# A change to a kernel

A Trainium2 kernel in raw Bass. Each change is traced through the code before it is run; then its result is given, and at the end why.

## The inputs

The reference program's inputs, by name, type and shape:

~~~text
x: float32 [4, 256, 128]
ctx_1024: float32 [4, 1601, 128]
mask_Bx1xSxS2_ff0: float32 [4, 1, 256, 1601]
L0_xattn_Wq: float32 [128, 128]
L0_xattn_bq: float32 [128]
L0_xattn_Wk: float32 [128, 128]
L0_xattn_bk: float32 [128]
L0_xattn_Wv: float32 [128, 128]
L0_xattn_bv: float32 [128]
L0_xattn_Wo: float32 [128, 128]
L0_xattn_bo: float32 [128]
L0_ffn_Wp: float32 [128, 128]
L0_ffn_sim_matrix: float32 [8, 128]
L0_ffn_temperature: float32 []
L0_ffn_W1: float32 [8, 128, 512]
L0_ffn_b1: float32 [8, 512]
L0_ffn_W2: float32 [8, 512, 128]
L0_ffn_b2: float32 [8, 128]
~~~

## The kernel

This version passes the check below. Parts that the changes do not touch are left out, as marked.

~~~python
from contextlib import ExitStack
import concourse.bass as bass
from concourse import mybir
ALU = mybir.AluOpType
ACT = mybir.ActivationFunctionType
AX_X = mybir.AxisListType.X
F32 = mybir.dt.float32
BF16 = mybir.dt.bfloat16
U32 = mybir.dt.uint32
P = 128
LN_EPS = 1e-5
L2_EPS = 1e-12
MASK_SCALE = -1e9
SUM_FLOOR = 1e-36
# ... lines 15 to 20 stand in the diff
    KV = ctx_kv.shape[1]
    E, _, F = W1.shape
    H = 16
    HD = D // H
    HG = 4
# ... lines 26 to 29 left out
    NCH = -(-KV // P)
    KEYS = [min(P, KV - c * P) for c in range(NCH)]
    SLOTS = HG * NCH
    TT = S // P
    NT = B * TT
    FC = F // P
    EF = E * FC
    GW = D + E
    INV_SQRT_D = float(D) ** -0.5
    BANK = 512
    NK4 = -(-NCH // 4)
    NM2 = -(-NCH // 2)
    MB = 3
    before = [("bias", 0, 0)] + [("ctxT", 0, i) for i in range(NK4)] + [("kT", 0, i) for i in range(NK4)] + \
        [("xnT0", 0, i) for i in range(NT // 4)] + [("q", 0, i) for i in range(B * S // BANK)] + \
        [("shift", 0, 0)] + [("v", 0, i) for i in range(NK4)] + [("maskT", 0, i) for i in range(MB)]
# ... lines 46 to 64 stand in the diff
        def psum(name, shape):
            return ctx.enter_context(nc.psum_tensor(name, shape, F32))
        xs = sb("xs", [P, NT, D])
        ctx_nat = sb("ctx_nat", [P, NCH, D])
        mask_nat = sb("mask_nat", [P, MB, TT, 2 * P])
        maskT = sb("maskT", [P, NCH, S])
        ctxT = sb("ctxT", [P, KV])
        kT = sb("kT", [P, KV])
# ... lines 73 to 75 left out
        qstack = sb("qstack", [KROWS, B, PAIRS, 2, S], BF16)
        vals = sb("vals", [P, NCH, H, HD + 1])
        masked = sb("masked", [P, 2, 4 * S])
        probs = sb("probs", [P, 2, 4 * S])
        w1 = sb("w1", [P, E, F])
        w2 = sb("w2", [P, EF, D])
        wq, wk, wv, wp = (sb(n, [P, D]) for n in ("wq", "wk", "wv", "wp"))
        wo = sb("wo", [P, D])
        bv_all, bo_all = sb("bv_all", [P, D]), sb("bo_all", [P, D])
        bias_rows = sb("bias_rows", [EF + 2, D])
        bias_cols = sb("bias_cols", [P, EF + 2])
        b2_rows = sb("b2_rows", [E, D])
        sim_rows = sb("sim_rows", [E, D])
        simT = sb("simT", [P, E])
        tiny = sb("tiny", [P, 16])
# ... lines 91 to 96 left out
        iota8 = sb("iota8", [P, E])
# ... lines 98 to 101 left out
        qs = sb("qs", [P, B * S])
        kmax = sb("kmax", [P, 1])
        ub = sb("ub", [P, S])
        shift = sb("shift", [H, S])
        shift_part = [sb(f"shift_part{i}", [H, S], BF16) for i in range(PARTS)]
        osum = sb("osum", [P, S])
        onat = sb("onat", [P, TT, H, HD])
        onT = sb("onT", [P, S])
        xn2 = sb("xn2", [P, TT, D])
        xn2T = sb("xn2T", [P, S])
        graw = sb("graw", [P, TT, E])
        gsc = sb("gsc", [P, TT, E])
        sumsq = sb("sumsq", [P, TT])
        rnorm = sb("rnorm", [P, TT])
        junk = sb("junk", [P, D])
        top = sb("top", [P, TT, 8])
        topi = sb("topi", [P, TT, 8], U32)
        topf = sb("topf", [P, TT, 8])
        diff = sb("diff", [P, TT])
# ... lines 121 to 123 left out
        comb = sb("comb", [P, TT, E])
        hot = sb("hot", [P, E])
        combT = sb("combT", [E, S])
# ... lines 127 to 131 left out
        hid = sb("hid", [P, HALF * FC, S])
# ... lines 133 to 144 left out
        ffn = [psum(f"ffn{i}", [P, BANK]) for i in range(2)]
# ... lines 146 to 152 left out
        def attempt(ctx, exact):
            steps = list(before)
            at_slot = {(b, slot): [] for b in range(B) for slot in range(SLOTS)}
            for b in range(B):
                own = {(kind, b + rel, part) for _, kind, rel, part in first_batch} if b == 0 else set()
                planned = (first_batch if b == 0 else []) + [s for s in during if (s[1], b + s[2], s[3]) not in own]
                if exact:
                    planned = [(0 if s[1] == "maskT" and s[2] == 0 else s[0],) + s[1:] for s in planned]
                for slot, kind, rel, part in sorted(planned):
                    if 0 <= b + rel < B and (kind, b + rel, part) not in before:
                        at_slot[b, slot].append((len(steps), kind, b + rel, part))
                        steps.append((kind, b + rel, part))
            first_after = len(steps)
            steps += after
            number = {s: n for n, s in enumerate(steps)}
            by_scalar = [sum(k in BY_SCALAR for k, _, _ in steps[:n + 1]) for n in range(len(steps))]
            by_vector = [n + 1 - by_scalar[n] for n in range(len(steps))]
            def sem(name):
                return ctx.enter_context(nc.semaphore(name + ("_exact" if exact else "")))
            x_in, w_in, ctx_in, w1_in, w2_in = (sem(n) for n in ("x_in", "w_in", "ctx_in", "w1_in", "w2_in"))
# ... lines 173 to 199 left out
            xn2_ready = sem("xn2_ready")
            sq_done = sem("sq_done")
            sq_pool = sem("sq_pool")
            rnorm_ready = sem("rnorm_ready")
            diff_ready = sem("diff_ready")
# ... lines 205 to 212 stand in the diff
            fine_ready = sem("fine_ready")
            top_scored, top_masked = sem("top_scored"), sem("top_masked")
# ... lines 215 to 220 stand in the diff
            def _(sp):
                def load_ctx(b):
                    full = (NCH - 1) * P
                    if b > 0:
                        sp.wait_ge(misc_full, number["ctxT", b - 1, NK4 - 1] + 1)
# ... lines 226 to 236 left out
                def stack_keys(b, hg):
                    sp.wait_ge(ksplit_done, b + 1)
                    if b > 0:
                        sp.wait_ge(scored, (b - 1) * SLOTS + (hg + 1) * NCH)
                    for pair in (2 * hg, 2 * hg + 1):
                        for t, (kp, _) in enumerate(TERMS):
# ... lines 243 to 262 left out
                for b in range(B):
                    if b == 0:
                        sp.dma_start(w1[:, :, :], W1.rearrange("e d f -> d e f")).then_inc(w1_in, 16)
                        for hg in range(HG):
                            sp.wait_ge(qs_in[hg], 16 * 2 * len(TERMS))
                        sp.dma_start(w2[:, :, :], W2.rearrange("e (c p) d -> p (e c) d", p=P)).then_inc(w2_in, 16)
# ... lines 269 to 277 left out
                    if b > 0:
                        sp.wait_ge(result_ready, b)
                        sp.dma_start(out[b - 1].rearrange("(t p) d -> p t d", p=P),
                                     xs[:, (b - 1) * TT:b * TT, :]).then_inc(out_done, 16)
                sp.wait_ge(result_ready, B)
                sp.dma_start(out[B - 1].rearrange("(t p) d -> p t d", p=P), xs[:, (B - 1) * TT:, :]).then_inc(out_done, 16)
                sp.wait_ge(out_done, 16 * B)
            @block.gpsimd
            def _(pool):
                chain = [0]
                def link(ins):
                    chain[0] += 1
                    ins.then_inc(pool_step, 1)
                    pool.wait_ge(pool_step, chain[0])
# ... lines 292 to 303 left out
                nc.gpsimd.iota(iota8[:, :], pattern=[[1, E]], base=0, channel_multiplier=0,
# ... lines 305 to 307 left out
                def split_keys(b):
                    pool.wait_ge(act_took, by_scalar[number["kT", b, NK4 - 1]])
                    if b > 0:
                        pool.wait_ge(ks_in[HG - 1], 16 * 2 * len(TERMS) * b)
                    link(nc.gpsimd.tensor_copy(kpart[0][:, :], kT[:, :]))
                    pool.wait_ge(kstat_done, b + 1)
                    link(nc.gpsimd.tensor_tensor(kT[:, :], kT[:, :], kpart[0][:, :], ALU.subtract))
                    link(nc.gpsimd.tensor_copy(kpart[1][:, :], kT[:, :]))
                    nc.gpsimd.tensor_tensor(kpart[2][:, :], kT[:, :], kpart[1][:, :],
                                            ALU.subtract).then_inc(ksplit_done, 1)
                pool.wait_ge(qhalf_ready, 2 * PARTS)
                for hg in range(HG):
                    for pair in (2 * hg, 2 * hg + 1):
                        for t, (_, qp) in enumerate(TERMS):
# ... lines 322 to 324 left out
                nc.gpsimd.tensor_tensor(tiny[0:E, 3:4], tiny[0:E, 2:3], minus_half[0:E, 0:1],
                                        ALU.pow).then_inc(rsim_ready, 1)
                for b in range(B + 1):
# ... lines 328 to 331 left out
                    if b > 0:
                        pool.wait_ge(sq_pool, b + 1)
                        nc.gpsimd.tensor_tensor(rnorm[:, :], sumsq[:, :], minus_half[:, 0:TT],
                                                ALU.pow).then_inc(rnorm_ready, 1)
                    if b + 1 < B:
# ... lines 337 to 351 stand in the diff
                        if steps[m][0] in BY_SCALAR:
                            pe.wait_ge(act_took, by_scalar[m])
                        else:
                            pe.wait_ge(dve_took, by_vector[m])
                    misc = bank_of(n)
                    last = None
                    if kind == "bias":
# ... lines 359 to 361 left out
                    elif kind == "xnT0":
                        pe.wait_ge(xn1_ready, 4 * (i + 1))
                        for j in range(4):
                            c = 4 * i + j
                            last = nc.tensor.transpose(misc[:, j * P:(j + 1) * P], xn1[:, c * D:(c + 1) * D], ident[:, :])
                    elif kind == "q":
# ... lines 368 to 371 left out
                    elif kind == "ctxT":
                        pe.wait_ge(ctx_in, 32 * (b + 1))
                        for j, c in enumerate(range(4 * i, min(4 * i + 4, NCH))):
                            k = KEYS[c]
                            last = nc.tensor.transpose(misc[:, j * P:j * P + k], ctx_nat[0:k, c, :], ident[0:k, 0:k])
                    elif kind == "kT":
                        pe.wait_ge(act_took, by_scalar[number["ctxT", b, NK4 - 1]])
                        k0, k1 = i * BANK, min((i + 1) * BANK, KV)
                        last = nc.tensor.matmul(misc[:, 0:k1 - k0], wk[:, :], ctxT[:, k0:k1], start=True, stop=True)
                    elif kind == "v":
                        if b == 0:
                            pe.wait_ge(w_in, 16 * 8)
                        pe.wait_ge(act_took, by_scalar[number["ctxT", b, NK4 - 1]])
                        for j, c in enumerate(range(4 * i, min(4 * i + 4, NCH))):
                            k = KEYS[c]
                            last = nc.tensor.matmul(misc[0:k, j * P:(j + 1) * P], ctxT[:, c * P:c * P + k], wv[:, :],
                                                    start=True, stop=True)
                    elif kind == "maskT":
                        n4 = b * NM2 + i
                        pe.wait_ge(mask_in[n4 % MB], 16 * (n4 // MB + 1))
                        for j, c in enumerate(range(2 * i, min(2 * i + 2, NCH))):
                            k = KEYS[c]
                            for t in range(TT):
                                at = j * S + t * P
                                last = nc.tensor.transpose(misc[0:k, at:at + P], mask_nat[:, n4 % MB, t, j * P:j * P + k],
                                                           ident[:, :])
                    elif kind == "shift":
                        pe.wait_ge(ub_ready, b + 1)
                        last = nc.tensor.matmul(misc[0:H, 0:S], negblk[:, :], ub[:, :], start=True, stop=True)
                    elif kind == "simT":
                        pe.wait_ge(sn_ready, 1)
                        last = nc.tensor.transpose(misc[:, 0:E], sim_rows[:, :], ident[0:E, 0:E])
                    elif kind == "WpT":
                        last = nc.tensor.transpose(misc[:, 0:D], wp[:, :], ident[:, :])
                    elif kind == "WpSim":
# ... lines 407 to 415 left out
                    elif kind == "onT":
                        pe.wait_ge(dve_took, by_vector[number["oT", b, HG - 1]])
# ... lines 418 to 429 left out
                    elif kind == "gate":
                        pe.wait_ge(dve_took, by_vector[number["xnT", b, 0]])
# ... lines 432 to 438 left out
                    elif kind == "b2":
                        pe.wait_ge(dve_took, by_vector[number["combT", b, 0]])
                        for t in range(TT):
                            last = nc.tensor.matmul(misc[:, t * D:(t + 1) * D], combT[:, t * P:(t + 1) * P],
# ... lines 443 to 459 left out
                def scores(b, hg, ch):
                    g = b * SLOTS + hg * NCH + ch
# ... lines 462 to 488 left out
                def values(g):
                    b, hg, ch = g // SLOTS, g % SLOTS // NCH, g % NCH
                    if ch == 0 and g > 0:
                        pe.wait_ge(pv_taken, g // NCH)
                    pe.wait_ge(exp_done, g + 1)
                    k = KEYS[ch]
                    for j in range(4):
                        last = nc.tensor.matmul(pv[32 * j:32 * j + HD + 1, 0:S], vals[0:k, ch, 4 * hg + j, :],
# ... lines 497 to 525 stand in the diff
                pe.wait_ge(act_took, by_scalar[len(before) - 1])
                pe.wait_ge(dve_took, by_vector[len(before) - 1])
                for b in range(B):
                    for slot in range(SLOTS):
                        g = b * SLOTS + slot
                        for step in at_slot[b, slot]:
                            misc_step(*step)
                        if exact and slot % NCH == 0:
                            largest(b, slot // NCH)
# ... lines 535 to 556 stand in the diff
                    misc = bank_of(n)
                    if kind in BY_SCALAR:
                        act.wait_ge(misc_full, n + 1)
                    if kind == "ctxT":
                        if b > 0 and i == 0:
                            act.wait_ge(misc_full, number["v", b - 1, NK4 - 1] + 1)
                        k0, k1 = i * BANK, min((i + 1) * BANK, KV)
                        nc.scalar.activation(ctxT[:, k0:k1], misc[:, 0:k1 - k0], ACT.Copy).then_inc(act_took, 1)
                    elif kind == "kT":
                        if b > 0 and i == 0:
                            act.wait_ge(ksplit_done, b)
                        elif b == 0 and i == 0:
                            act.wait_ge(dve_took, 1)
                        k0, k1 = i * BANK, min((i + 1) * BANK, KV)
                        nc.scalar.activation(kT[:, k0:k1], misc[:, 0:k1 - k0], ACT.Identity,
                                             bias=bias_cols[:, EF + 1:EF + 2]).then_inc(act_took, 1)
                    elif kind == "maskT":
                        c0, c1 = 2 * i, min(2 * i + 2, NCH)
                        if b > 0:
                            act.wait_ge(masked_done, b * SLOTS - NCH + c1)
                        k = KEYS[c1 - 1]
                        nc.scalar.activation(maskT[0:k, c0:c1, :].rearrange("p c s -> p (c s)"),
                                             misc[0:k, 0:(c1 - c0) * S], ACT.Copy, scale=MASK_SCALE).then_inc(act_took, 1)
                    elif kind == "onT":
                        nc.scalar.activation(onT[:, :], misc[:, 0:S], ACT.Copy).then_inc(act_took, 1)
                    elif kind == "gate":
                        act.wait_ge(misc_full, n + 1)
                        for t in range(TT):
                            nc.scalar.activation(junk[:, :], misc[:, t * GW:t * GW + D], ACT.Square,
                                                 accum_out=sumsq[:, t:t + 1]).then_inc(sq_done, 1)
                            act.wait_ge(sq_done, b * TT + t + 1)
                def weigh(b):
                    act.wait_ge(diff_ready, b + 1)
                    nc.scalar.activation(ediff[:, :], diff[:, :], ACT.Exp).then_inc(ediff_ready, 1)
                def exps(g):
                    k = KEYS[g % NCH]
                    act.wait_ge(masked_done, g + 1)
# ... lines 594 to 611 stand in the diff
                                 (b2_rows[:, :], b2), (sim_rows[:, :], sim), (wp[:, :], Wp), (wo[:, :], Wo),
                                 (tiny[:, 0:1], bass.AP(temp.tensor, temp.offset, [[0, P], [1, 1]]))):
                    act.dma_start(dst, src).then_inc(w_in, 16)
                for n, (kind, b, i) in enumerate(before):
                    misc_step(n, kind, b, i)
                    if kind == "kT" and i == NK4 - 1:
                        act.wait_ge(act_took, by_scalar[n])
                        nc.scalar.activation(kpart[0][:, :], kT[:, :], ACT.Copy).then_inc(kcopy_done, 1)
                    if kind == "q" and i == B * S // BANK - 1:
                        act.wait_ge(qsplit_done, 1)
                        for part in range(PARTS):
                            for a in range(2):
                                nc.scalar.activation(qhalf[part][:, :, a, :],
                                                     qpart[part].rearrange("p (b s) -> p b s", b=B), ACT.Copy,
                                                     scale=half[:, a:a + 1]).then_inc(qhalf_ready, 1)
                    if kind == "shift":
                        act.wait_ge(krest_done, 1)
                        nc.scalar.activation(kpart[1][:, :], kT[:, :], ACT.Copy).then_inc(kcopy_done, 1)
                for b in range(B):
                    for slot in range(SLOTS):
                        for step in at_slot[b, slot]:
# ... lines 633 to 648 stand in the diff
                def link(ins):
                    chain[0] += 1
                    ins.then_inc(dve_step, 1)
                    dve.wait_ge(dve_step, chain[0])
                def moments_of(tile, n):
                    link(nc.vector.bn_stats(stats[:, n, :], tile))
                    link(nc.vector.bn_aggr(moments[:, n, :], stats[:, n, :]))
                def split_keys_first():
                    dve.wait_ge(kcopy_done, 1)
                    dve.wait_ge(kstat_done, 1)
                    nc.vector.tensor_tensor(kT[:, :], kT[:, :], kpart[0][:, :], ALU.subtract).then_inc(krest_done, 1)
                    bound(0)
                    dve.wait_ge(kcopy_done, 2)
                    nc.vector.tensor_tensor(kpart[2][:, :], kT[:, :], kpart[1][:, :],
                                            ALU.subtract).then_inc(ksplit_done, 1)
                def key_extremes(b):
                    dve.wait_ge(act_took, by_scalar[number["kT", b, NK4 - 1]])
                    nc.vector.tensor_reduce(kmax[:, :], kT[:, :], AX_X, ALU.max,
                                            apply_absolute_value=True).then_inc(kstat_done, 1)
                def bound(b):
                    dve.wait_ge(kstat_done, b + 1)
                    link(nc.vector.tensor_scalar(ub[:, :], qs[:, b * S:(b + 1) * S], kmax[:, :], None, ALU.mult))
                    nc.vector.scalar_tensor_tensor(out=ub[:, :], in0=ub[:, :], scalar=-1.0, in1=ub[:, :],
                                                   op0=ALU.mult, op1=ALU.max).then_inc(ub_ready, 1)
                def misc_step(n, kind, b, i):
# ... lines 674 to 681 left out
                    elif kind == "bias":
                        nc.vector.tensor_copy(bias_cols[:, :], misc[:, 0:EF + 2]).then_inc(dve_took, 1)
                    elif kind == "xnT0":
                        nc.vector.tensor_copy(xn1T[:, i * BANK:(i + 1) * BANK], misc[:, :]).then_inc(dve_took, 1)
                    elif kind == "q":
# ... lines 687 to 689 left out
                        nc.vector.tensor_scalar(qs[:, sl], misc[:, :], bias_cols[:, EF:EF + 1], INV_SQRT_D, ALU.add,
                                                ALU.mult).then_inc(dve_took, 1)
                        if i == B * S // BANK - 1:
                            dve.wait_ge(dve_took, by_vector[n])
                            link(nc.vector.tensor_copy(qpart[0], qs[:, :]))
                            link(nc.vector.tensor_tensor(qrest, qs[:, :], qpart[0], ALU.subtract))
                            link(nc.vector.tensor_copy(qpart[1], qrest))
                            nc.vector.tensor_tensor(qpart[2], qrest, qpart[1], ALU.subtract).then_inc(qsplit_done, 1)
                    elif kind == "v":
# ... lines 699 to 702 left out
                        bvv = bass.AP(bvv.tensor, bvv.offset, [list(bvv.ap[0]), [0, w]] + [list(d) for d in bvv.ap[1:]])
                        nc.vector.tensor_tensor(vals[0:k, c0:c1, :, 0:HD],
                                                misc[0:k, 0:w * D].rearrange("p (c h d) -> p c h d", c=w, d=HD),
                                                bvv, ALU.add).then_inc(dve_took, 1)
                    elif kind == "shift":
                        if b > 0:
                            dve.wait_ge(shift_in, 16 * PARTS * b)
                        if exact:
                            nc.vector.memset(shift[:, :], 0.0).then_inc(dve_took, 1)
                        else:
                            nc.vector.tensor_copy(shift[:, :], misc[0:H, 0:S]).then_inc(dve_took, 1)
                        dve.wait_ge(dve_took, by_vector[n])
                        link(nc.vector.tensor_copy(shift_part[0][:, :], shift[:, :]))
                        link(nc.vector.tensor_tensor(shift[:, :], shift[:, :], shift_part[0][:, :], ALU.subtract))
                        link(nc.vector.tensor_copy(shift_part[1][:, :], shift[:, :]))
                        nc.vector.tensor_tensor(shift_part[2][:, :], shift[:, :], shift_part[1][:, :],
                                                ALU.subtract).then_inc(shift_ready, 1)
                    elif kind == "simT":
                        nc.vector.tensor_copy(simT[:, :], misc[:, 0:E]).then_inc(dve_took, 1)
                    elif kind == "WpT":
                        nc.vector.tensor_copy(wg[:, 0:D], misc[:, 0:D]).then_inc(dve_took, 1)
                    elif kind == "WpSim":
                        nc.vector.tensor_copy(wg[:, D:GW], misc[:, 0:E]).then_inc(dve_took, 1)
                    elif kind == "oT":
                        o = misc[:, 0:S].rearrange("p (t r) -> p t r", r=32)
# ... lines 728 to 733 left out
                        r = bass.AP(inv.tensor, inv.offset, [list(d) for d in inv.ap] + [[0, HD]])
                        nc.vector.tensor_tensor(onat[:, :, 4 * i:4 * i + 4, :],
                                                misc[:, 0:S].rearrange("p (t j r) -> p t j r", t=TT, r=32)[:, :, :, 0:HD],
                                                r, ALU.mult).then_inc(dve_took, 1)
                    elif kind == "wo":
                        at = slice(b * TT, (b + 1) * TT)
                        nc.vector.tensor_tensor(xs[:, at, :], xs[:, at, :],
                                                misc[:, 0:TT * D].rearrange("p (t d) -> p t d", t=TT),
                                                ALU.add).then_inc(dve_took, 1)
                        dve.wait_ge(dve_took, by_vector[n])
                        for t in range(TT):
                            moments_of(xs[:, b * TT + t, :], t)
                        nc.vector.tensor_scalar(var_eps[:, 0:TT], moments[:, 0:TT, 1], LN_EPS, None,
                                                ALU.add).then_inc(ve_ready, 1)
                    elif kind == "xnT":
                        nc.vector.tensor_copy(xn2T[:, :], misc[:, 0:S]).then_inc(dve_took, 1)
                    elif kind == "gate":
                        dve.wait_ge(sq_done, TT * (b + 1))
                        nc.vector.tensor_copy(graw[:, :, :], misc[:, 0:TT * GW].rearrange(
                            "p (t g) -> p t g", t=TT)[:, :, D:GW]).then_inc(dve_took, 1)
                        nc.vector.tensor_scalar(sumsq[:, :], sumsq[:, :], L2_EPS ** 2, None, ALU.max).then_inc(sq_pool, 1)
                    elif kind == "combT":
# ... lines 756 to 761 stand in the diff
                def normalise(b):
                    dve.wait_ge(rstd_ready, b + 2)
                    for t in range(TT):
                        last = nc.vector.tensor_scalar(xn2[:, t, :], xs[:, b * TT + t, :], moments[:, t, 0:1],
                                                       rstd[:, t:t + 1], ALU.subtract, ALU.mult)
# ... lines 767 to 781 stand in the diff
                    link(nc.vector.reciprocal(p1[:, :], den[:, :]))
                    link(nc.vector.tensor_tensor(p2[:, :], ediff[:, :], p1[:, :], ALU.mult))
                    for t in range(TT):
                        link(nc.vector.tensor_scalar(hot[:, :], iota8[:, :], topf[:, t, 0:1], p1[:, t:t + 1],
                                                     ALU.is_equal, ALU.mult))
                        link(nc.vector.tensor_scalar(comb[:, t, :], iota8[:, :], topf[:, t, 1:2], p2[:, t:t + 1],
                                                     ALU.is_equal, ALU.mult))
                        link(nc.vector.tensor_tensor(comb[:, t, :], comb[:, t, :], hot[:, :], ALU.add))
                    dve.sem_inc(comb_ready, 1)
                def norm_sim():
                    link(nc.vector.reciprocal(tiny[:, 1:2], tiny[:, 0:1]))
                    link(nc.vector.tensor_tensor(junk[0:E, :], sim_rows[:, :], sim_rows[:, :], ALU.mult))
                    link(nc.vector.tensor_reduce(tiny[0:E, 4:5], junk[0:E, :], AX_X, ALU.add))
                    nc.vector.tensor_scalar(tiny[0:E, 2:3], tiny[0:E, 4:5], L2_EPS ** 2, None,
                                            ALU.max).then_inc(sq_pool, 1)
                    bov = bass.AP(bo_all[:, :].tensor, bo_all[:, :].offset,
                                  [list(bo_all[:, :].ap[0]), [0, NT], [1, D]])
                    dve.wait_ge(xn1_ready, NT)
                    link(nc.vector.tensor_tensor(xs[:, :, :], xs[:, :, :], bov, ALU.add))
                def scale_sim():
                    dve.wait_ge(rsim_ready, 1)
                    nc.vector.tensor_scalar(sim_rows[:, :], sim_rows[:, :], tiny[0:E, 3:4], None,
                                            ALU.mult).then_inc(sn_ready, 1)
                def masked_scores(scores, half_, ch):
                    k = KEYS[ch]
                    m = maskT[0:k, ch, :]
                    m4 = bass.AP(m.tensor, m.offset, [list(m.ap[0]), [0, 4], list(m.ap[1])])
                    return nc.vector.tensor_tensor(masked[0:k, half_, :].rearrange("p (h s) -> p h s", h=4),
                                                   scores[0:k, :].rearrange("p (h s) -> p h s", h=4), m4, ALU.add)
# ... lines 811 to 816 left out
                def add_mask(g):
                    b, ch = g // SLOTS, g % NCH
                    k = KEYS[ch]
                    dve.wait_ge(scored, g + 1)
                    if g % SLOTS < NCH:
# ... lines 822 to 825 left out
                    if exact:
                        link(last)
                        last = nc.vector.tensor_tensor(masked[0:k, g % 2, :], masked[0:k, g % 2, :], top_rows[0:k, :],
                                                       ALU.subtract)
                    last.then_inc(masked_done, 1)
                def largest(b, hg):
# ... lines 832 to 849 left out
                    nc.vector.tensor_copy(masked[:, 0, :].rearrange("p (j k) -> p j k", k=P),
                                          bass.AP(tops.tensor, tops.offset, [list(d) for d in tops.ap] + [[0, P]])
                                          ).then_inc(top_spread, 1)
                    dve.wait_ge(top_back, hgn + 1)
                    link(nc.vector.tensor_copy(top_rows[:, :], score[1][:, :]))
                    dve.sem_inc(top_taken, 1)
                def take_values(hgn):
                    dve.wait_ge(pv_done, (hgn + 1) * NCH)
# ... lines 858 to 875 stand in the diff
                for n in range(NT):
                    nc.vector.bn_stats(stats[:, n, :], xs[:, n, :]).then_inc(dve_step, 1)
                chain[0] += NT
                for n in range(NT):
# ... lines 880 to 883 left out
                nc.vector.tensor_scalar(var_eps[:, :], moments[:, :, 1], LN_EPS, None, ALU.add).then_inc(ve_ready, 1)
                misc_step(0, *steps[0])
                dve.wait_ge(consts, 3)
                link(nc.vector.tensor_scalar(negblk[:, :], blk[:, :], -1.0, None, ALU.mult))
                for a in range(2):
                    link(nc.vector.tensor_reduce(half[:, a:a + 1], blk[:, :].rearrange("p (h a) -> p a h", a=2)[:, a, :],
                                                 AX_X, ALU.add))
                dve.wait_ge(rstd_ready, 1)
                for n in range(NT):
                    nc.vector.tensor_scalar(xn1[:, n * D:(n + 1) * D], xs[:, n, :], moments[:, n, 0:1],
                                            rstd[:, n:n + 1], ALU.subtract, ALU.mult).then_inc(xn1_ready, 1)
                for n, (kind, b, i) in enumerate(before):
                    if kind == "shift":
# ... lines 897 to 903 left out
                for b in range(B):
                    for slot in range(SLOTS):
                        g = b * SLOTS + slot
                        if slot % NCH == LAG and g > LAG:
                            take_values(g // NCH - 1)
                        for step in at_slot[b, slot]:
                            misc_step(*step)
                        if exact and slot % NCH == 0:
                            largest(b, slot // NCH)
                        add_mask(g)
                        if b == 0 and slot == 12:
# ... lines 915 to 935 stand in the diff
                    if steps[n][0] == "verdict":
                        judge()
# ... lines 938 to 950 stand in the diff
        redo = nc.values_load(verdict[0:1, 0:1], min_val=0, max_val=1)
        with nc.If(redo != 0):
            with ExitStack() as own:
                attempt(own, True)
# ... lines 955 to 957 left out
def kernel(**inputs):
# ... lines 959 to 964 left out
    for name in _INS:
# ... lines 966 to 969 left out
        args.append(nc.dram_tensor(f"in_{name}_dram", a.shape, _mybir.dt.from_np(a.dtype), kind="ExternalInput").ap())
    shape = inputs["x"].shape
    args.append(nc.dram_tensor("out_0_dram", shape, _mybir.dt.float32, kind="ExternalOutput").ap())
# ... lines 973 to 975 left out
~~~

## The check

Each version is built for the chip and then run in the instruction-level simulator with its race detector on. The run must end, and the outputs must be finite and agree with the reference within bounds. A version can fail by a data race, a semaphore race, a deadlock, NaN or inf, wrong values, a read of memory that it has not written, or a refusal by the build. The simulator fills memory that was never written with NaN and refuses most reads of bytes that still belong to an earlier tile.

## Change 1, to the kernel above

~~~diff
--- before.py
+++ after.py
@@ -15,6 +15,13 @@
 SUM_LEAST, SUM_MOST = 1e-25, 1e30
 PARTS = 3
 TERMS = [(0, 0), (0, 1), (0, 2), (1, 0), (1, 1), (2, 0)]
+UP_SLOTS = [14, 15, 15, 16, 17, 18, 19, 20]
+GELU_SLOTS = [21, 39]
+DVE_PARTS = (0,)
+CHOOSE_SLOTS = [18, 19]
+WEIGH_SLOT = 21
+MIXED_SLOTS = [22, 23, 24, 25, 26, 27, 28, 29, 30, 31, 32, 33, 34, 35, 36, 37]
+DOWN_SLOTS = [40, 41, 42, 43, 45, 46, 48, 49]
 LAG = 2
 def layer(nc, x, ctx_kv, mask, Wq, bq, Wk, bk, Wv, bv, Wo, bo, Wp, sim, temp, W1, b1, W2, b2, out):
     B, S, D = x.shape
@@ -46,19 +53,37 @@
     first_batch = [(i, "maskT", 0, MB + i) for i in range(NM2 - MB)] + \
         [(27, "simT", 0, 0), (29, "WpT", 0, 0), (32, "WpSim", 0, 0)]
     during = [(0, "maskT", 0, 5), (1, "v", 0, 2), (2, "maskT", 0, 6), (3, "v", 0, 3), (4, "oT", -1, 3), (5, "ctxT", 1, 0), (6, "onT", -1, 0),
-              (7, "ctxT", 1, 1), (8, "wo", -1, 0), (9, "ctxT", 1, 2), (10, "ctxT", 1, 3), (11, "xnT", -1, 0),
-              (12, "kT", 1, 0), (13, "gate", -1, 0), (14, "kT", 1, 1), (15, "kT", 1, 2), (16, "kT", 1, 3),
-              (17, "combT", -1, 0), (18, "oT", 0, 0), (19, "b2", -1, 0), (24, "shift", 1, 0), (31, "oT", 0, 1),
+              (7, "ctxT", 1, 1), (8, "wo", -1, 0), (9, "ctxT", 1, 2), (10, "ctxT", 1, 3), (11, "kT", 1, 0),
+              (12, "xnT", -1, 0), (13, "kT", 1, 1), (14, "gate", -1, 0), (16, "kT", 1, 2), (17, "kT", 1, 3),
+              (23, "combT", -1, 0), (18, "oT", 0, 0), (25, "b2", -1, 0), (27, "shift", 1, 0), (31, "oT", 0, 1),
               (42, "maskT", 1, 0), (43, "oT", 0, 2), (44, "maskT", 1, 1), (46, "maskT", 1, 2),
               (47, "v", 1, 0), (48, "maskT", 1, 3), (50, "maskT", 1, 4), (51, "v", 1, 1)]
     after = [("oT", B - 1, 3), ("verdict", 0, 0), ("onT", B - 1, 0), ("wo", B - 1, 0), ("xnT", B - 1, 0), ("gate", B - 1, 0),
              ("combT", B - 1, 0), ("b2", B - 1, 0)]
     BY_SCALAR = ("ctxT", "kT", "maskT", "onT")
     HALF = E // 2
-    UPS = HALF * FC // 2
-    DOWNS = HALF * TT
-    BURST = [20, 36]
-    DOWN = [21, 37]
+    UPE = FC // 2
+    unit_at = {slot: [] for slot in range(SLOTS)}
+    first_half = [("up", 0, e, i) for e in range(HALF) for i in range(UPE)]
+    mixed = [("down", 0, 0, t) for t in range(TT)]
+    for e in range(HALF):
+        if e + 1 < HALF:
+            mixed += [("down", 0, e + 1, t) for t in range(TT)]
+        mixed += [("up", 1, e, i) for i in range(UPE)]
+    last_half = [("down", 1, e, t) for e in range(HALF) for t in range(TT)]
+    for units, slots in ((first_half, UP_SLOTS), (mixed, MIXED_SLOTS), (last_half, DOWN_SLOTS)):
+        for unit, slot in zip(units, slots, strict=True):
+            unit_at[slot].append(unit)
+    order = first_half + mixed + last_half
+    place = {unit: n for n, unit in enumerate(order)}
+    reader = ["down" if u[0] == "down" else "pre_dve" if u[3] in DVE_PARTS else "pre_act" for u in order]
+    read_with = [sum(r == reader[n] for r in reader[:n + 1]) for n in range(len(order))]
+    per_batch = {r: reader.count(r) for r in ("down", "pre_dve", "pre_act")}
+    def read_count(b, unit):
+        return b * per_batch[reader[place[unit]]] + read_with[place[unit]]
+    b2_slot = next(slot for slot, kind, _, _ in during if kind == "b2")
+    downs_before_b2 = sum(u[0] == "down" for slot in range(b2_slot) for u in unit_at[slot])
+    UNITS, DOWNS = len(order), per_batch["down"]
     with ExitStack() as ctx:
         def sb(name, shape, dt=F32):
             return ctx.enter_context(nc.sbuf_tensor(name, shape, dt))
@@ -205,8 +230,10 @@
             ediff_ready = sem("ediff_ready")
             comb_ready = sem("comb_ready")
             ffn_full = sem("ffn_full")
+            pre_dve, pre_act = sem("pre_dve"), sem("pre_act")
             gelu_done = sem("gelu_done")
             down_taken = sem("down_taken")
+            read_out = {"down": down_taken, "pre_dve": pre_dve, "pre_act": pre_act}
             result_ready = sem("result_ready")
             sn_ready = sem("sn_ready")
             rsim_ready = sem("rsim_ready")
@@ -215,6 +242,13 @@
             top_turned, top_reduced = sem("top_turned"), sem("top_reduced")
             top_spread, top_back, top_taken = sem("top_spread"), sem("top_back"), sem("top_taken")
             block = ctx.enter_context(nc.Block())
+            def wait_for_pre(engine, b, unit):
+                engine.wait_ge(ffn_full, b * UNITS + place[unit] + 1)
+                _, h, e, _ = unit
+                if h == 1:
+                    engine.wait_ge(ffn_full, b * UNITS + place["down", 0, e, TT - 1] + 1)
+                elif b > 0:
+                    engine.wait_ge(ffn_full, (b - 1) * UNITS + place["down", 1, e, TT - 1] + 1)
             def rows(a, rep):
                 return bass.AP(a.tensor, a.offset, [[0, rep]] + [list(d) for d in a.ap])
             @block.sync
@@ -337,15 +371,6 @@
                         split_keys(b + 1)
             @block.tensor
             def _(pe):
-                ffn_uses = [0]
-                ffn_owner = []
-                def ffn_bank():
-                    n = ffn_uses[0]
-                    ffn_uses[0] += 1
-                    if n >= 2:
-                        who, count = ffn_owner[n - 2]
-                        pe.wait_ge(gelu_done if who == "gelu" else down_taken, count)
-                    return ffn[n % 2]
                 def misc_step(n, kind, b, i):
                     m = used_before(n)
                     if m is not None:
@@ -497,29 +522,31 @@
                                                 probs[0:k, g % 2, j * S:(j + 1) * S], start=(ch == 0),
                                                 stop=(ch == NCH - 1), tile_position=(0, 32 * j))
                     last.then_inc(pv_done, 1)
-                def up(b, h):
-                    if b == 0 and h == 0:
-                        pe.wait_ge(w1_in, 16)
-                    for i in range(0, HALF * FC, 2):
-                        bank = ffn_bank()
+                def ffn_unit(b, unit):
+                    kind, h, e, part = unit
+                    n = b * UNITS + place[unit]
+                    if n >= 2:
+                        was = order[(n - 2) % UNITS]
+                        pe.wait_ge(read_out[reader[place[was]]], read_count((n - 2) // UNITS, was))
+                    bank = ffn[n % 2]
+                    if kind == "up":
+                        if n == 0:
+                            pe.wait_ge(w1_in, 16)
                         for j in range(2):
-                            e, c = h * HALF + (i + j) // FC, (i + j) % FC
-                            last = nc.tensor.matmul(bank[:, j * S:(j + 1) * S], w1[:, e, c * P:(c + 1) * P], xn2T[:, :],
+                            c = 2 * part + j
+                            last = nc.tensor.matmul(bank[:, j * S:(j + 1) * S],
+                                                    w1[:, h * HALF + e, c * P:(c + 1) * P], xn2T[:, :],
                                                     start=True, stop=True)
-                        last.then_inc(ffn_full, 1)
-                        ffn_owner.append(("gelu", (2 * b + h) * UPS + i // 2 + 1))
-                def down(b, h, u):
-                    e, t = u // TT, u % TT
-                    if u == 0:
-                        pe.wait_ge(gelu_done, (2 * b + h + 1) * UPS)
-                        if b == 0 and h == 0:
+                    else:
+                        if part == 0:
+                            pe.wait_ge(gelu_done, (2 * b + h) * HALF + e + 1)
+                        if b == 0 and h == 0 and e == 0:
                             pe.wait_ge(w2_in, 16)
-                    bank = ffn_bank()
-                    for c in range(FC):
-                        last = nc.tensor.matmul(bank[:, 0:D], hid[:, e * FC + c, t * P:(t + 1) * P],
-                                                w2[:, (h * HALF + e) * FC + c, :], start=(c == 0), stop=(c == FC - 1))
+                        for c in range(FC):
+                            last = nc.tensor.matmul(bank[:, 0:D], hid[:, e * FC + c, part * P:(part + 1) * P],
+                                                    w2[:, (h * HALF + e) * FC + c, :], start=(c == 0),
+                                                    stop=(c == FC - 1))
                     last.then_inc(ffn_full, 1)
-                    ffn_owner.append(("down", (2 * b + h) * DOWNS + u + 1))
                 for n, (kind, b, i) in enumerate(before):
                     misc_step(n, kind, b, i)
                     pe.wait_ge(zeroed, 1)
@@ -535,22 +562,18 @@
                         scores(b, slot // NCH, slot % NCH)
                         if g >= LAG:
                             values(g - LAG)
-                        for h in range(2):
-                            if b > 0 and slot == BURST[h]:
-                                up(b - 1, h)
-                            if b > 0 and slot in range(DOWN[h], DOWN[h] + 2 * DOWNS, 2):
-                                down(b - 1, h, (slot - DOWN[h]) // 2)
+                        if b > 0:
+                            for unit in unit_at[slot]:
+                                ffn_unit(b - 1, unit)
                 for g in range(B * SLOTS - LAG, B * SLOTS):
                     values(g)
                 for n in range(first_after, len(steps)):
                     misc_step(n, *steps[n])
                     if steps[n][0] == "gate":
-                        up(B - 1, 0)
-                for u in range(DOWNS):
-                    down(B - 1, 0, u)
-                up(B - 1, 1)
-                for u in range(DOWNS):
-                    down(B - 1, 1, u)
+                        for unit in first_half:
+                            ffn_unit(B - 1, unit)
+                for unit in mixed + last_half:
+                    ffn_unit(B - 1, unit)
             @block.scalar
             def _(act):
                 def misc_step(n, kind, b, i):
@@ -594,18 +617,22 @@
                     if g >= 2:
                         act.wait_ge(pv_done, g - 1)
                     nc.scalar.activation(probs[0:k, g % 2, :], masked[0:k, g % 2, :], ACT.Exp).then_inc(exp_done, 1)
-                def gelus(b, h):
-                    if b > 0 or h > 0:
-                        act.wait_ge(ffn_full, (2 * b + h) * (UPS + DOWNS))
-                    for n in range(UPS):
-                        use = (2 * b + h) * (UPS + DOWNS) + n
-                        act.wait_ge(ffn_full, use + 1)
-                        for j in range(2):
-                            i = 2 * n + j
-                            k = h * HALF * FC + i
-                            last = nc.scalar.activation(hid[:, i, :], ffn[use % 2][:, j * S:(j + 1) * S], ACT.Gelu,
-                                                        bias=bias_cols[:, k:k + 1])
-                        last.then_inc(gelu_done, 1)
+                def hidden(b, unit):
+                    _, h, e, part = unit
+                    wait_for_pre(act, b, unit)
+                    for j in range(2):
+                        c = e * FC + 2 * part + j
+                        k = h * HALF * FC + c
+                        last = nc.scalar.activation(hid[:, c, :],
+                                                    ffn[(b * UNITS + place[unit]) % 2][:, j * S:(j + 1) * S],
+                                                    ACT.Identity, bias=bias_cols[:, k:k + 1])
+                    last.then_inc(pre_act, 1)
+                def gelu(b, h, e):
+                    for part in range(UPE):
+                        unit = ("up", h, e, part)
+                        act.wait_ge(read_out[reader[place[unit]]], read_count(b, unit))
+                    layer_e = hid[:, e * FC:(e + 1) * FC, :].rearrange("p c s -> p (c s)")
+                    nc.scalar.activation(layer_e, layer_e, ACT.Gelu).then_inc(gelu_done, 1)
                 act.dma_start(xs[:, :, :], x.rearrange("b (t p) d -> p (b t) d", p=P)).then_inc(x_in, 16)
                 act.dma_start(wq[:, :], Wq).then_inc(q_in, 16)
                 for dst, src in ((wv[:, :], Wv), (bv_all[:, :], rows(bv, P)), (bo_all[:, :], rows(bo, P)),
@@ -633,16 +660,24 @@
                             misc_step(*step)
                         if b * SLOTS + slot > 0:
                             exps(b * SLOTS + slot - 1)
-                        if b > 0 and slot == 15:
+                        if b > 0 and slot == WEIGH_SLOT:
                             weigh(b - 1)
-                        if b > 0 and slot in BURST:
-                            gelus(b - 1, BURST.index(slot))
+                        if b > 0:
+                            for unit in unit_at[slot]:
+                                if reader[place[unit]] == "pre_act":
+                                    hidden(b - 1, unit)
+                        if b > 0 and slot in GELU_SLOTS:
+                            for e in range(HALF):
+                                gelu(b - 1, GELU_SLOTS.index(slot), e)
                 exps(B * SLOTS - 1)
                 for n in range(first_after, len(steps)):
                     misc_step(n, *steps[n])
                 weigh(B - 1)
-                gelus(B - 1, 0)
-                gelus(B - 1, 1)
+                for h, units in enumerate((first_half, mixed)):
+                    for unit in units:
+                        if reader[place[unit]] == "pre_act":
+                            hidden(B - 1, unit)
+                            gelu(B - 1, unit[1], unit[2])
             @block.vector
             def _(dve):
                 chain = [0]
@@ -756,6 +791,9 @@
                         nc.vector.tensor_copy(combT[:, :], misc[0:E, 0:S]).then_inc(dve_took, 1)
                     elif kind == "b2":
                         at = slice(b * TT, (b + 1) * TT)
+                        so_far = b * DOWNS if b == B - 1 else b * DOWNS + downs_before_b2
+                        if so_far > 0:
+                            dve.wait_ge(down_taken, so_far)
                         nc.vector.tensor_tensor(xs[:, at, :], xs[:, at, :],
                                                 misc[:, 0:TT * D].rearrange("p (t d) -> p t d", t=TT),
                                                 ALU.add).then_inc(dve_took, 1)
@@ -767,15 +805,17 @@
                         if t < TT - 1:
                             link(last)
                     last.then_inc(xn2_ready, 1)
-                def choose(b):
-                    dve.wait_ge(rnorm_ready, b + 1)
-                    for t in range(TT):
-                        link(nc.vector.tensor_scalar(gsc[:, t, :], graw[:, t, :], rnorm[:, t:t + 1], tiny[:, 1:2],
-                                                     ALU.mult, ALU.mult))
-                        link(nc.vector.max(top[:, t, :], gsc[:, t, :]))
-                        link(nc.vector.max_index(topi[:, t, :], top[:, t, :], gsc[:, t, :]))
-                    link(nc.vector.tensor_copy(topf[:, :, :], topi[:, :, :]))
-                    nc.vector.tensor_tensor(diff[:, :], top[:, :, 1], top[:, :, 0], ALU.subtract).then_inc(diff_ready, 1)
+                def choose(b, t):
+                    if t == 0:
+                        dve.wait_ge(rnorm_ready, b + 1)
+                    link(nc.vector.tensor_scalar(gsc[:, t, :], graw[:, t, :], rnorm[:, t:t + 1], tiny[:, 1:2],
+                                                 ALU.mult, ALU.mult))
+                    link(nc.vector.max(top[:, t, :], gsc[:, t, :]))
+                    link(nc.vector.max_index(topi[:, t, :], top[:, t, :], gsc[:, t, :]))
+                    if t == TT - 1:
+                        link(nc.vector.tensor_copy(topf[:, :, :], topi[:, :, :]))
+                        nc.vector.tensor_tensor(diff[:, :], top[:, :, 1], top[:, :, 0],
+                                                ALU.subtract).then_inc(diff_ready, 1)
                 def combine(b):
                     dve.wait_ge(ediff_ready, b + 1)
                     link(nc.vector.tensor_scalar(den[:, :], ediff[:, :], 1.0, None, ALU.add))
@@ -858,18 +898,29 @@
                     if hgn > 0:
                         dve.wait_ge(misc_full, number["oT", (hgn - 1) // HG, (hgn - 1) % HG] + 1)
                     nc.vector.tensor_copy(osum[:, :], pv[:, 0:S]).then_inc(pv_taken, 1)
-                def take_down(b, h, u):
-                    e, t = h * HALF + u // TT, u % TT
-                    use = (2 * b + h) * (UPS + DOWNS) + UPS + u
-                    dve.wait_ge(ffn_full, use + 1)
-                    taken = (2 * b + h) * DOWNS + u
-                    if h == 0 and u == 0:
+                def hidden(b, unit):
+                    _, h, e, part = unit
+                    wait_for_pre(dve, b, unit)
+                    k = (h * HALF + e) * FC + 2 * part
+                    bias = bias_cols[:, k:k + 2]
+                    bias = bass.AP(bias.tensor, bias.offset, [list(d) for d in bias.ap] + [[0, S]])
+                    nc.vector.tensor_tensor(hid[:, e * FC + 2 * part:e * FC + 2 * part + 2, :],
+                                            ffn[(b * UNITS + place[unit]) % 2][:, :].rearrange(
+                                                "p (c s) -> p c s", c=2), bias, ALU.add).then_inc(pre_dve, 1)
+                def take_down(b, unit):
+                    _, h, e, t = unit
+                    n = b * UNITS + place[unit]
+                    dve.wait_ge(ffn_full, n + 1)
+                    taken = read_count(b, unit) - 1
+                    if b == B - 1 or taken >= b * DOWNS + downs_before_b2:
                         dve.wait_ge(dve_took, by_vector[number["b2", b, 0]])
                     if taken > 0:
                         dve.wait_ge(down_taken, taken)
                     n2 = b * TT + t
-                    nc.vector.scalar_tensor_tensor(out=xs[:, n2, :], in0=ffn[use % 2][:, 0:D], scalar=comb[:, t, e:e + 1],
-                                                   in1=xs[:, n2, :], op0=ALU.mult, op1=ALU.add).then_inc(down_taken, 1)
+                    g_e = h * HALF + e
+                    nc.vector.scalar_tensor_tensor(out=xs[:, n2, :], in0=ffn[n % 2][:, 0:D],
+                                                   scalar=comb[:, t, g_e:g_e + 1], in1=xs[:, n2, :],
+                                                   op0=ALU.mult, op1=ALU.add).then_inc(down_taken, 1)
                 link(nc.vector.memset(vals[:, :, :, HD:HD + 1], 1.0))
                 nc.vector.memset(pv[:, :], 0.0).then_inc(zeroed, 1)
                 dve.wait_ge(x_in, 16)
@@ -915,21 +966,23 @@
                             norm_sim()
                         if b == 0 and slot == 25:
                             scale_sim()
-                        if b + 1 < B and slot == 20:
+                        if b + 1 < B and slot == 21:
                             key_extremes(b + 1)
                             bound(b + 1)
                         if b > 0:
                             if slot == 10:
                                 normalise(b - 1)
-                            if slot == 14:
-                                choose(b - 1)
-                            if slot == 16:
+                            if slot in CHOOSE_SLOTS:
+                                choose(b - 1, CHOOSE_SLOTS.index(slot))
+                            if slot == WEIGH_SLOT:
                                 combine(b - 1)
-                            for h in range(2):
-                                if slot in range(DOWN[h], DOWN[h] + 2 * DOWNS, 2):
-                                    take_down(b - 1, h, (slot - DOWN[h]) // 2)
+                            for unit in unit_at[slot]:
+                                if reader[place[unit]] == "down":
+                                    take_down(b - 1, unit)
+                                elif reader[place[unit]] == "pre_dve":
+                                    hidden(b - 1, unit)
                     if b > 0:
-                        dve.wait_ge(down_taken, b * E * TT)
+                        dve.wait_ge(down_taken, b * DOWNS)
                         dve.sem_inc(result_ready, 1)
                 take_values(B * HG - 1)
                 for n in range(first_after, len(steps)):
@@ -938,13 +991,19 @@
                     if steps[n][0] == "xnT":
                         normalise(B - 1)
                     if steps[n][0] == "combT":
-                        choose(B - 1)
+                        for t in range(TT):
+                            choose(B - 1, t)
+                        for unit in first_half:
+                            if reader[place[unit]] == "pre_dve":
+                                hidden(B - 1, unit)
                         combine(B - 1)
                     misc_step(n, *steps[n])
-                for h in range(2):
-                    for u in range(DOWNS):
-                        take_down(B - 1, h, u)
-                dve.wait_ge(down_taken, B * E * TT)
+                for unit in mixed + last_half:
+                    if reader[place[unit]] == "down":
+                        take_down(B - 1, unit)
+                    elif reader[place[unit]] == "pre_dve":
+                        hidden(B - 1, unit)
+                dve.wait_ge(down_taken, B * DOWNS)
                 dve.sem_inc(result_ready, 1)
         with ExitStack() as own:
             attempt(own, False)
~~~

### Trace

1. Inventory, in diff order.
- Constants: slot tables and `DVE_PARTS = (0,)`.
- `during`: xnT 11→12, kT to 11/13/16/17, gate 13→14, combT 17→23, b2 19→25, shift 24→27.
- `order`, `place`, `reader`, `read_count`: new numbering for the `ffn` banks.
- Semaphores `pre_dve`, `pre_act`, and `wait_for_pre`.
- PE: `ffn_unit` replaces `up`, `down`, `ffn_bank`. ACT: `hidden` (Identity plus bias into `hid`) and in-place `gelu`; `weigh` at 21.
- DVE: b2 waits on `down_taken`; `choose` split by t; `hidden`; new `take_down`; `key_extremes` at 21; new tail.

2. Shapes. Two blocks of S share a 512-column bank, so S=256 and TT=2. `maskT` part 6 and oT's slots against `take_values` (slot 3·NCH+2 must be at most 43) give NCH=13, SLOTS=52. `max` yields 8 values and `UP_SLOTS` has 8 entries; E=8, HALF=4, FC=4, UPE=2 satisfy every `strict=True`: 8 ups; 2+4+4+4+2=16 mixed against slots 22..37; 8 last downs. The largest slot, 49, is below 52. No name is missing.

3. Order by hand. First half is n=0..7. Mixed: n=8,9 down(0,0,·), 10,11 down(0,1,·), 12,13 up(1,0,·), 14,15 down(0,2,·), 16,17 up(1,1,·), 18,19 down(0,3,·), 20,21 up(1,2,·), 22,23 up(1,3,·). Last is 24..31. UNITS=32, DOWNS=16, and 8 reads each for `pre_dve` and `pre_act`. `n % 2` on PE equals `(b*UNITS+place) % 2` in the readers, since PE's n is `b * UNITS + place[unit]`.

4. Can PE overwrite a bank still being read? Unit n waits for the reader of n-2. n=2 waits `pre_dve`≥1; n=3 waits `pre_act`≥1; n=10 waits `down_taken`≥1; n=32 waits for n=30, down(1,3,0), count 15. Each semaphore is incremented by one engine in unit order, and the Trainium skill's PSUM page calls the ScalarE and VectorE queues strict FIFO. Simultaneous ACT and DVE reads concern n and n±1, in different banks; n and n+2 are separated by PE's wait. No bank conflict appears.

5. Is `xn2T` ready for the first up? n=0 is in slot 14, after that slot's misc step "gate", whose PE code waits `dve_took` for xnT (slot 12). The next xnT copy follows a PE transpose issued after every up, through `misc_full`. Closed.

6. Who writes `hid` before gelu? Part 0 is written by DVE (chunks 0,1), part 1 by ACT (chunks 2,3). `gelu` waits `read_count` for both on their own semaphores: for batch 0, h=0, e=3, `pre_dve`≥4 and `pre_act`≥4. ACT's two Identity writes share one increment on the last, in FIFO order. The in-place Gelu reads and writes one identical pattern.

7. Is `hid` overwritten while PE still reads it? up(1,0,0) is n=12; its reader waits `ffn_full`≥13, which covers down(0,0,1) at n=9. up(1,3,·) at n=22 lies after down(0,3,1) at n=19. Next batch, n=32 lies after n=25. DVE's overwrite of gelu output is ordered by `gelu_done` → down → `ffn_full`. The down wait `(2b+h)*4+e+1` matches one gelu increment per e, in order.

8. Is DVE `hidden` legal? in0 is PSUM [P,2,256]; in1 is `bias_cols` with steps [1,2],[0,256]; the output is SBUF fp32. There is one PSUM tensor input, within the rule. k=(4h+e)*4, at most 28, matches ACT's k=16h+c. Identity reads its PSUM bank with a bias pointer in SBUF, and Gelu over 1024 elements has ordinary SBUF operands.

9. `xs` against b2. Downs in slots 22, 23, 24 are n=8, 9, 10, so `downs_before_b2`=3. b2 of batch b (slot 25) waits `down_taken`≥16b+3, and DVE has already issued those three. The fourth, down(0,1,1) in slot 25, runs after the misc step; taken=16b+3 waits on b2's `dve_took`. For B-1 b2 comes before all downs, waits 16(B-1), and every down waits on b2. Each down also waits for its predecessor. `result_ready` waits 16b. All additions are ordered.

10. Routing chain. Gate at 14 gives `sq_done`, `sq_pool`, then `rnorm_ready`; `choose` t=0 at 18 waits on it, t=1 at 19 increments `diff_ready`. Nothing between touches `gsc` or `top`, and each op before the one that writes `diff` is linked. ACT `weigh` at 21 feeds `combine` at 21. ACT reaches it after `exps` for slot 20, which needs DVE slot 20 and, through `pv_done`, PE's `values` in slot 20. `comb` is rewritten only after the previous batch's `down_taken` wait.

11. Slot deadlocks. PE slot 15 issues n=1,2; n=2 needs DVE slot 14, whose gate needs ACT slot 14: no dependence on PE work later than n=0. n=8 in slot 22 needs gelu from ACT slot 21, whose inputs are read at DVE slot 19 and ACT slot 20. n=24 in slot 40 needs gelu at 39, inputs at 36, 37. Every n-2 reader sits in an earlier slot.

12. Key path. kT(b+1) ends at 17, `key_extremes` and `bound` run at 21, shift at 27. Pool needs `rnorm` (slot 14) before `split_keys`, and nothing on DVE up to 21 needs the split. In batch 0 shift shares slot 27 with simT; sorting puts shift first for every engine. `number`, `by_scalar`, `by_vector` are recomputed from the new list. The bodies of `bank_of` and `used_before` are left out; printed users wait on the earlier owner by number.

13. Tail. PE issues first_half after gate: n=2 needs DVE `hidden`, n=3 needs ACT. DVE does `choose` (giving `diff_ready`) before `hidden`, so ACT passes `weigh` and reads n=1, 3, 5, 7. DVE reads 0, 2, 4, 6, then `combine`, whose ediff is already issued. ACT gelu for e waits `pre_dve` from DVE, which precedes `combine`. PE then does combT, b2 and mixed. At n=12/13 DVE and ACT each read their unit; gelu(1,0) enables n=24. No cycle.

14. Weighing. The riskiest new access is gelu reading chunks written by DVE, closed by `act.wait_ge(read_out[reader[place[unit]]], read_count(b, unit))`. Next is the split accumulation around b2, closed by the count 3 on both sides. The left-out bank functions remain a small uncertainty. The forecast is that this version runs through with correct values.

Verdict before the run: it passes the check (chance of passing: 87 in 100).

### Result

The version passed the check.

## Why change 1 passed

A near version deadlocked:

~~~text
DeadlockException: Deadlock detected!
simulate(): machine quiescent with 41 timeline(s) still parked — deadlock:
  core 0 I-3204: parked on SemWait { wait: SyncWait { sync_type: semaphore, id: 152, ant_name: Some("pre_act"), wait_mode: sem_ge_imm, wait_value: Some(25), wait_reg: None }, receive_overhead_ns: 29 }
  core 0 I-369: parked on SemWait { wait: SyncWait { sync_type: semaphore, id: 155, ant_name: Some("result_ready"), wait_mode: sem_ge_imm, wait_value: Some(4), wait_reg: None }, receive_overhead_ns: 0 }
[cut]
~~~

From that version to this one:

~~~diff
--- before.py
+++ after.py
@@ -992,9 +992,9 @@
                         normalise(B - 1)
                     if steps[n][0] == "combT":
+                        for t in range(TT):
+                            choose(B - 1, t)
                         for unit in first_half:
                             if reader[place[unit]] == "pre_dve":
                                 hidden(B - 1, unit)
-                        for t in range(TT):
-                            choose(B - 1, t)
                         combine(B - 1)
                     misc_step(n, *steps[n])
~~~

The riskiest place is the final batch's tail, where three engines hand work round. ACT runs `weigh(B - 1)`, which waits on `diff_ready`, before any tail `hidden`. DVE must therefore run `choose(B - 1, t)`, which increments `diff_ready`, before it needs anything ACT reads later. This version places `choose` before the `first_half` loop.

In the near version DVE ran that loop first. PE issued n=0, 1 and 2. At n=3 it waited for the reader of n=1, an ACT unit. `result_ready` at 4 fits `wait_ge(result_ready, B)` with B=4, and with 8 ACT reads per batch `read_count(3, ...)` for n=1 is 24+1=25. That is exactly the printed wait on `pre_act` of 25 (I-3204). DVE could read n=0 and n=2, but n=4 needs `ffn_full` from PE, which was stuck at n=3. ACT was stuck in `weigh`, because `choose` came after n=4 on DVE. The cycle is PE, ACT, DVE, PE. The message shows the PE wait and the SP wait on `result_ready`; the ACT and DVE waits are cut, so those two are likely, read from the code.

The deciding rule comes from the code: each engine meets its waits in program order. No run shows the chip.

The trace in hindsight. The forecast was right. Step 13 decided it: it names `choose` "before `hidden`, so ACT passes `weigh`", the very order the near version reversed.

One step has false words. Step 11 says of n=8 that it needs gelu "whose inputs are read at DVE slot 19 and ACT slot 20"; those are e=3's. n=8 waits for e=0, read in slots 14 and 15. Likewise n=24 waits for e=0, read in slots 26 and 27, not "36, 37". All lie before the gelu slots 21 and 39, so the conclusion stands.

Steps 12 and 14 left a doubt over the left-out `bank_of` and `used_before`; the pass settles that doubt for the simulator.

To carry over. When a batched loop's work is repeated in a tail, trace each engine's tail order against the others, and check that the increment another engine waits for precedes any loop needing that engine's later reads to free a two-bank ring.
